# A change to a kernel

A Trainium2 kernel in raw Bass. Each change is traced through the code before it is run; then its result is given, and at the end why.

## The inputs

From the reference program:

~~~python
kernel_name = 'mk_seq_postln_d1_jaxref_r4_ce3286'
_drawn_inputs = setup_inputs
def setup_inputs(seed: int=0):
    np.random.seed(seed)
    _w = jnp.asarray
    def _L0_attn_setup():
        import jax, jax.numpy as jnp
        import numpy as np
        NUM_HEADS = 16
        ENCODER_DIM = 256
        HEAD_DIM = ENCODER_DIM // NUM_HEADS
        BATCH, SEQ_LEN = (2, 512)
        def alibi_slopes(num_heads):
            x = (2.0 ** 8) ** (1.0 / num_heads)
            return jnp.asarray([1.0 / x ** (i + 1) for i in range(num_heads)], dtype=jnp.float32)
        key = jax.random.key(seed)
        ks = jax.random.split(key, 9)
        d = ENCODER_DIM
        s = 0.02
        return {'inputs': jax.random.normal(ks[0], (BATCH, SEQ_LEN, d), dtype=jnp.float32), 'Wq': jax.random.normal(ks[1], (d, d), dtype=jnp.float32) * s, 'bq': jax.random.normal(ks[2], (d,), dtype=jnp.float32) * s, 'Wk': jax.random.normal(ks[3], (d, d), dtype=jnp.float32) * s, 'bk': jax.random.normal(ks[4], (d,), dtype=jnp.float32) * s, 'Wv': jax.random.normal(ks[5], (d, d), dtype=jnp.float32) * s, 'bv': jax.random.normal(ks[6], (d,), dtype=jnp.float32) * s, 'Wo': jax.random.normal(ks[7], (d, d), dtype=jnp.float32) * s, 'bo': jax.random.normal(ks[8], (d,), dtype=jnp.float32) * s}
    _L0_attn_in = _L0_attn_setup()
    def _L0_ffn_setup():
        import jax, jax.numpy as jnp
        import numpy as np
        E = 8
        key = jax.random.key(seed)
        k0, k1, k2, k3 = jax.random.split(key, 4)
        B, S, H, F = (4, 1024, 256, 1024)
        x = jax.random.normal(k0, (B, S, H), jnp.float32)
        Wr = jax.random.normal(k1, (E, H), jnp.float32) * 0.02
        W1 = jax.random.normal(k2, (E, H, F), jnp.float32) * 0.02
        b1 = jnp.zeros((E, F), jnp.float32)
        W2 = jax.random.normal(k3, (E, F, H), jnp.float32) * 0.02
        b2 = jnp.zeros((E, H), jnp.float32)
        return {'x': x, 'Wr': Wr, 'W1': W1, 'b1': b1, 'W2': W2, 'b2': b2}
    _L0_ffn_in = _L0_ffn_setup()
    _d = {'L0_attn_inputs': _L0_attn_in['inputs'], 'L0_attn_Wq': _L0_attn_in['Wq'], 'L0_attn_bq': _L0_attn_in['bq'], 'L0_attn_Wk': _L0_attn_in['Wk'], 'L0_attn_bk': _L0_attn_in['bk'], 'L0_attn_Wv': _L0_attn_in['Wv'], 'L0_attn_bv': _L0_attn_in['bv'], 'L0_attn_Wo': _L0_attn_in['Wo'], 'L0_attn_bo': _L0_attn_in['bo'], 'L0_ffn_Wr': _L0_ffn_in['Wr'], 'L0_ffn_W1': _L0_ffn_in['W1'], 'L0_ffn_b1': _L0_ffn_in['b1'], 'L0_ffn_W2': _L0_ffn_in['W2'], 'L0_ffn_b2': _L0_ffn_in['b2']}
    _x0 = _d['L0_attn_inputs']
    _d['L0_attn_inputs'] = jax.random.normal(jax.random.fold_in(jax.random.key(seed), 1), (16, 512, 256), dtype=_x0.dtype)
    del _x0
    return _d
def setup_inputs(seed=0):
    import zlib
    import numpy as np
    out = dict(_drawn_inputs(seed))
    spreads = {'L0_ffn_b1': (0.0, 0.8), 'L0_ffn_b2': (0.0, 0.601)}
    factors = {'L0_attn_Wq': 8.0,
     'L0_attn_bq': 35.298,
     'L0_attn_Wk': 8.0,
     'L0_attn_bk': 64.0,
     'L0_attn_bv': 8.0,
     'L0_attn_bo': 2.939,
     'L0_ffn_Wr': 8.0,
     'L0_ffn_W1': 3.968,
     'L0_ffn_W2': 3.695}
    for name, (base, spread) in spreads.items():
        noise = np.random.default_rng([zlib.crc32(name.encode()), seed]).standard_normal(out[name].shape)
        drawn = base * np.exp(spread * noise) if base else spread * noise
        out[name] = jnp.asarray(drawn.astype(out[name].dtype))
    for name, factor in factors.items():
        out[name] = (out[name] * factor).astype(out[name].dtype)
    return out
~~~

## The kernel

This version passes the check below. Parts that the changes do not touch are left out, as marked.

~~~python
from contextlib import ExitStack
import concourse.bass as bass
from concourse import mybir
F32 = mybir.dt.float32
F32R = mybir.dt.float32r
ALU = mybir.AluOpType
ACT = mybir.ActivationFunctionType
AX_X = mybir.AxisListType.X
P = 128
BATCH, SEQ, DIM = 16, 512, 256
HEADS, HEAD_DIM = 16, 16
TILES = SEQ // P
CH = DIM // P
GROUPS = HEADS // 4
EXPERTS, HIDDEN = 8, 1024
HC = HIDDEN // P
EPS = 1e-5
QSCALE = HEAD_DIM ** -0.5
HALF = 64
PAIRS = HEADS // 2
Q_HIGH, Q_LOW = (0, 2), (2, 1)
K_HIGH, K_LOW = (1, 2), (0, 1)
ROW_BIAS = 3 * HEAD_DIM
ROW_MAX = ROW_BIAS + 2
ROWS_MAX = ROW_MAX
ROWS_EXP = ROW_MAX + 2
LOADS = 12 * 16
M_LOADS = 4 * 16
STEPS = 64
USES = ((3, "v", 0), (11, "v", 1), (15, "nm", 1), (19, "proj", 0), (27, "proj", 1), (35, "proj", 2), (39, "nm", 0),
        (43, "proj", 3), (51, "wo", 0), (59, "wo", 1))
LATE = ("proj", "wo")
SPLIT_AT = {11: 0, 14: 1}
INVERT_AT = {8: 0, 10: 1, 18: 2, 22: 3}
CTX_HIGH_AT = 37
CTX_LOW_AT = {40: 0, 46: 1}
LN_AT = {54: 0, 62: 1}
NORM_AT = {5: 0, 7: 1}
KEPT = 2
MOVES = 5 * 16
PRESENT = {"proj": (-2, 13), "v": (-1, 14), ("nm", 0): (-1, 14), ("nm", 1): (0, 15),
           "wo": (1, 16)}
FIRST, LAST = -2, BATCH
def within(s, lo, hi):
    return lo <= s <= hi
def uses_of(s):
    return [(u, kind, i) for u, kind, i in USES if within(s, *PRESENT[(kind, i) if kind == "nm" else kind])]
def used(s, kind, i):
    order = [(k, j) for _, k, j in uses_of(s)]
    here = order.index((kind, i)) + 1
    return sum(len(uses_of(r)) for r in range(FIRST, s)) + here
class Linear:
    def __init__(self, pair, step, start):
        self.pair, self.step, self.start = pair, step, start
    def __add__(self, n):
        return Linear(self.pair, self.step, self.start + n)
    def __sub__(self, n):
        return self + -n
    def __mul__(self, n):
        return Linear(self.pair, self.step * n, self.start * n)
def count(x):
    return x.pair * x.step + x.start if isinstance(x, Linear) else x
def wait(eng, semaphore, x):
    if isinstance(x, Linear) or x > 0:
        eng.wait_ge(semaphore, count(x))
def attention(nc, io, y1, q_parts_dram, k_parts_dram, rows_dram, inv_dram):
    with ExitStack() as ctx:
        def sb(name, shape, dt=F32):
            return ctx.enter_context(nc.sbuf_tensor(name, shape, dt))
        def ps(name, shape):
            return ctx.enter_context(nc.psum_tensor(name, shape, F32))
        def sem(name):
            return ctx.enter_context(nc.semaphore(name))
        ident = sb("ident", [P, P])
        w_hi = sb("w_hi", [P, 4, CH, DIM], F32R)
        w_lo = sb("w_lo", [P, 4, CH, DIM], F32R)
        b_qk = sb("b_qk", [P, 2, CH])
        bv = sb("bv", [P, CH])
        bo = sb("bo", [P, DIM])
        xt = sb("xt", [P, CH, SEQ])
        xt_hi = sb("xt_hi", [P, CH, SEQ], F32R)
        xt_lo = sb("xt_lo", [P, CH, SEQ], F32R)
        parts = [sb(f"{n}_parts", [P, 2, CH, SEQ], F32R) for n in "qk"]
        qs = [sb(f"qs{i}", [P, PAIRS, SEQ], F32R) for i in range(2)]
        ks = [sb(f"ks{i}", [P, PAIRS, SEQ], F32R) for i in range(2)]
        vals = [sb(f"vals{i}", [P, TILES, HEADS, 32]) for i in range(2)]
        mx = sb("mx", [P, CH, TILES, 8])
        m_parts = [sb(f"m_parts{f}", [8, 2, SEQ], F32R) for f in range(CH)]
        probs = sb("probs", [P, 8, SEQ])
        ctx_t = sb("ctx_t", [P, KEPT, SEQ])
        ctx_rows = sb("ctx_rows", [P, CH, SEQ])
        sums = sb("sums", [HEADS, SEQ])
        inv = sb("inv", [HEADS, SEQ])
        inv_wide = sb("inv_wide", [P, CH, SEQ])
        ct_hi = sb("ct_hi", [P, CH, SEQ], F32R)
        ct_lo = sb("ct_lo", [P, CH, SEQ], F32R)
        x_res = sb("x_res", [P, TILES, DIM])
        res = sb("res", [P, TILES, DIM])
        stats = sb("stats", [P, TILES, 6])
        moments = sb("moments", [P, TILES, 2])
        rstd = sb("rstd", [P, TILES])
        power = sb("power", [P, TILES])
        normed = sb("normed", [P, TILES, DIM])
        ps_exp = [ps(f"ps_exp{i}", [P, SEQ]) for i in range(2)]
        ps_pv = ps("ps_pv", [P, SEQ])
        ps_max = [ps(f"ps_max{i}", [P, 2, SEQ]) for i in range(2)]
        ps_side = ps("ps_side", [P, SEQ])
        ident_in = sem("ident_in")
        const_in = sem("const_in")
        weight_in = sem("weight_in")
        rows_in = sem("rows_in")
        rows_set = sem("rows_set")
        weight_hi = sem("weight_hi")
        weight_lo = sem("weight_lo")
        cleared = sem("cleared")
        bv_wide = sem("bv_wide")
        bo_full = sem("bo_full")
        bo_ready = sem("bo_ready")
        x_in = sem("x_in")
        xres_in = sem("xres_in")
        xres_ready = sem("xres_ready")
# ... lines 122 to 125 left out
        part_high = sem("part_high")
        ct_high = sem("ct_high")
        nm_high = sem("nm_high")
        ct_low = sem("ct_low")
        ctx_moved = [sem(f"ctx_moved{i}") for i in range(KEPT)]
        inv_done = sem("inv_done")
        inv_saved = sem("inv_saved")
        inv_landed = sem("inv_landed")
        ctx_scaled = sem("ctx_scaled")
        saved = [[sem(f"{n}{f}_saved") for f in range(CH)] for n in "qk"]
        landed = [sem(f"landed{f}") for f in range(CH)]
        max_full = sem("max_full")
        max_read = sem("max_read")
        m_landed = [sem(f"m_landed{f}") for f in range(CH)]
        exp_full = sem("exp_full")
        exp_done = sem("exp_done")
        pv_done = sem("pv_done")
# ... lines 143 to 155 left out
        w_raw = [probs[:, i, :].rearrange("p (c n) -> p c n", c=CH) for i in range(4)]
        bv_cols = inv_wide[:, 0, 0:DIM].rearrange("p (c m) -> p c m", c=CH)
        block = ctx.enter_context(nc.Block())
        def slots(eng, slot):
            for s in range(FIRST, LAST + 2):
                slot(s, s % 2)
        def has_a(s):
            return within(s, -2, BATCH - 3)
        def has_m(s):
            return within(s, -1, BATCH - 2)
        def has_e(s):
            return within(s, 0, BATCH - 1)
        def has_w(s):
            return within(s, 1, BATCH)
        def uses_at(s, u):
            return [(kind, i) for at, kind, i in uses_of(s) if at == u]
        @block.sync
        def _(sync):
# ... lines 174 to 185 left out
            for i in range(2):
                for odd in range(2):
                    row = HALF * odd + ROW_BIAS
                    sync.dma_start(qs[i][row:row + 2].bitcast(F32), rows_dram[2:4, odd]).then_inc(rows_set, 16)
                    sync.dma_start(ks[i][row:row + 4].bitcast(F32), rows_dram[:, odd]).then_inc(rows_set, 16)
            def save(s, f, k):
                a = s + 2
                wait(sync, landed[f], a * LOADS)
                for dram in ((q_parts_dram, k_parts_dram)[k],):
                    for part in range(2):
                        if part == 0:
                            sync.wait_ge(part_high, a * 4 + 2 * f + k + 1)
                        else:
                            sync.wait_ge(side_read, used(s, "proj", 2 * f + k))
                        sync.dma_start(dram[part, 8 * f:8 * f + 8], parts[k][:, part, f, :].bitcast(F32)).then_inc(saved[k][f], 16)
            def load(a, e, f):
                for k, dram, stack, blocks in ((0, q_parts_dram, qs, (Q_HIGH, Q_LOW)), (1, k_parts_dram, ks, (K_HIGH, K_LOW))):
                    sync.wait_ge(saved[k][f], a * 32 + 32)
                    for part in range(2):
                        first, times = blocks[part]
                        for odd in range(2):
                            for again in range(times):
                                row = HALF * odd + (first + again) * HEAD_DIM
                                sync.dma_start(
                                    stack[e][row:row + HEAD_DIM, 4 * f:4 * f + 4, :].bitcast(F32),
                                    dram[part, 8 * f:8 * f + 8].rearrange("(c t) r n -> t r c n", t=2)[odd]
                                    ).then_inc(landed[f], 16)
            def maxima(s, e, f):
                sync.wait_ge(side_read, used(s, "nm", f))
                for odd in range(2):
                    for part in range(2):
                        row = HALF * odd + ROW_MAX + part
                        sync.dma_start(qs[e][row:row + 1, 4 * f:4 * f + 4, :].bitcast(F32),
                                       m_parts[f][4 * odd:4 * odd + 4, part:part + 1, :].bitcast(F32)).then_inc(m_landed[f], 16)
            def move(b, g):
                sync.wait_ge(ctx_kept, b * GROUPS + g + 1)
                wait(sync, ct_low, b * 2)
                for j in range(4):
                    row = (4 * g + j) * HEAD_DIM % P
                    sync.dma_start(ctx_rows[row:row + HEAD_DIM, g // 2, :],
                                   ctx_t[32 * j:32 * j + HEAD_DIM, g % KEPT, :]).then_inc(ctx_moved[g % KEPT], 16)
                sync.dma_start(sums[4 * g:4 * g + 4, :], ctx_t[HEAD_DIM:P:32, g % KEPT, :]).then_inc(ctx_moved[g % KEPT], 16)
            def widen(b):
                sync.wait_ge(inv_done, b * 4 + 4)
                sync.dma_start(inv_dram, inv[:]).then_inc(inv_saved, 16)
                sync.wait_ge(inv_saved, b * 16 + 16)
                for c in range(CH):
                    sync.dma_start(inv_wide[:, c, :], inv_dram[8 * c:8 * c + 8].rearrange("h (a n) -> h a n", a=1).to_broadcast([8, HEAD_DIM, SEQ])
                                   ).then_inc(inv_landed, 16)
            def slot(s, e):
                if has_w(s):
                    if s > 1:
                        sync.wait_ge(side_read, used(s - 1, "wo", 1))
                    sync.dma_start(x_res[:], x_view[s - 1]).then_inc(xres_in, 16)
                    move(s - 1, GROUPS - 1)
                if has_m(s):
                    wait(sync, exp_full, s * STEPS)
                    load(s + 1, 1 - e, 1)
                if has_w(s - 1):
                    sync.wait_ge(ln_done, s * 2 - 2)
                    sync.dma_start(y_view[s - 2], normed[:]).then_inc(y_saved, 16)
                if has_w(s):
                    widen(s - 1)
                if has_e(s):
                    maxima(s, e, 1)
                if has_a(s):
                    sync.wait_ge(xt_low, s * 2 + 6)
                    if s + 3 < BATCH:
                        sync.dma_start(xt[:], xt_view[s + 3]).then_inc(x_in, 16)
                    save(s, 0, 0)
                if has_e(s):
                    move(s, 0)
                if has_a(s):
                    save(s, 0, 1)
                if has_e(s):
                    move(s, 1)
                if has_a(s):
                    wait(sync, exp_full, s * STEPS + STEPS // 2)
                    load(s + 2, e, 0)
                if has_m(s):
                    maxima(s, 1 - e, 0)
                if has_e(s):
                    move(s, 2)
                if has_a(s):
                    save(s, 1, 0)
                    save(s, 1, 1)
            slots(sync, slot)
            sync.wait_ge(y_saved, BATCH * 16)
        @block.tensor
        def _(pe):
            pe.wait_ge(ident_in, 16)
            def three_products(out, pairs):
                n = len(pairs)
                for i, (l_hi, l_lo, r_hi, r_lo) in enumerate(pairs):
                    nc.tensor.matmul(out, l_hi, r_hi, start=i == 0, stop=False)
                    nc.tensor.matmul(out, l_hi, r_lo, start=False, stop=False)
                    last = nc.tensor.matmul(out, l_lo, r_hi, start=False, stop=i == n - 1)
                return last
            def scores_for_exp(b, e, u):
                tick, j = u // 4, u % 4
                head, kt = 4 * (tick // 4) + j, tick % 4
                c, low = head // 2, HALF * (head % 2)
                if u % (STEPS // 2) == 0:
                    pe.wait_ge(m_landed[u // (STEPS // 2)], b * M_LOADS + M_LOADS)
                wait(pe, exp_done, b * STEPS + u - 1)
                nc.tensor.matmul(ps_exp[u % 2][:], ks[e][low:low + ROWS_EXP, c, kt * P:(kt + 1) * P],
                                 qs[e][low:low + ROWS_EXP, c, :], start=True, stop=True).then_inc(exp_full, 1)
            def probs_times_values(b, e, tick):
                g, kt = tick // 4, tick % 4
                if kt == 0:
                    wait(pe, ctx_kept, b * GROUPS + g)
                pe.wait_ge(exp_done, b * STEPS + 4 * tick + 4)
                for j in range(4):
                    last = nc.tensor.matmul(ps_pv[32 * j:32 * j + 32, :], vals[e][:, kt, 4 * g + j, :],
                                            probs[:, 4 * (tick % 2) + j, :], start=kt == 0, stop=kt == 3)
                last.then_inc(pv_done, 1)
            def scores_for_max(a, e, n):
                c, qt = n // TILES, n % TILES
                if n % 16 == 0:
                    pe.wait_ge(landed[n // 16], a * LOADS + LOADS)
                wait(pe, max_read, a * 32 + n - 1)
                for odd in (1, 0):
                    low = HALF * odd
                    last = nc.tensor.matmul(ps_max[n % 2][:, odd, :], qs[e][low:low + ROWS_MAX, c, qt * P:(qt + 1) * P],
                                            ks[e][low:low + ROWS_MAX, c, :], start=True, stop=True)
                last.then_inc(max_full, 1)
            def fill(kind, i, s):
                wait(pe, side_read, used(s, kind, i) - 1)
                if kind == "proj":
                    if s == FIRST and i == 0:
# ... lines 316 to 326 left out
                if kind == "wo":
                    pe.wait_ge(ct_low, s * 2)
                    for h in range(2):
                        t = slice((2 * i + h) * P, (2 * i + h + 1) * P)
                        last = three_products(ps_side[:, h * DIM:(h + 1) * DIM], [
                            (ct_hi[:, c, t], ct_lo[:, c, t], w_hi[:, 3, c], w_lo[:, 3, c]) for c in range(CH)])
                if kind == "nm":
                    pe.wait_ge(max_read, (s if i else s + 1) * 32 + 16 + 16 * i)
# ... lines 335 to 337 left out
            def values_bias():
                pe.wait_ge(bv_wide, CH)
                pe.wait_ge(weight_in, 16 * 4)
                for c in range(CH):
                    last = nc.tensor.matmul(ps_pv[:, 0:DIM], bv_cols[:, c], w_raw[3][:, c], start=c == 0, stop=c == CH - 1)
                last.then_inc(bo_full, 1)
            def slot(s, e):
# ... lines 345 to 347 left out
                if s == 0:
                    pe.wait_ge(bo_ready, 1)
                    pe.wait_ge(cleared, 4)
                for u in range(STEPS):
                    if has_e(s):
                        scores_for_exp(s, e, u)
                    if u % 4 == 1:
                        if u > 1 and has_e(s):
                            probs_times_values(s, e, u // 4 - 1)
                        if u == 1 and has_w(s):
                            probs_times_values(s - 1, 1 - e, 15)
                    if u % 2 == 0 and has_m(s):
                        scores_for_max(s + 1, 1 - e, u // 2)
                    for kind, i in uses_at(s, u):
                        fill(kind, i, s)
            slots(pe, slot)
        @block.scalar
        def _(act):
            act.wait_ge(const_in, 16 * 7)
            act.wait_ge(weight_hi, 5)
            def exponential(b, e, u):
                tick = u // 4
                if u % 4 == 0:
                    wait(act, pv_done, b * 16 + tick - 1)
                act.wait_ge(exp_full, b * STEPS + u + 1)
                nc.scalar.activation(probs[:, u % 8, :], ps_exp[u % 2][:], ACT.Exp).then_inc(exp_done, 1)
            def keep_context(b, s, g):
                act.wait_ge(pv_done, b * 16 + 4 * g + 4)
                wait(act, ctx_moved[g % KEPT], (b * GROUPS + g) // KEPT * MOVES)
                nc.scalar.activation(ctx_t[:, g % KEPT, :], ps_pv[:], ACT.Copy).then_inc(ctx_kept, 1)
            def context_high(s):
                act.wait_ge(ctx_scaled, s)
                if s > 1:
                    act.wait_ge(side_full, used(s - 1, "wo", 1))
                nc.scalar.activation(ct_hi[:], ctx_rows[:], ACT.Copy).then_inc(ct_high, 1)
            def input_high(i, s):
                if i == 0:
                    act.wait_ge(x_in, s * 16 + 48)
                    if has_m(s):
                        act.wait_ge(side_full, used(s, "v", 1))
                nc.scalar.activation(xt_hi[:, i], xt[:, i], ACT.Copy).then_inc(xt_high, 1)
            def read(kind, i, s, e):
                act.wait_ge(side_full, used(s, kind, i))
                if kind == "proj":
                    k, f = i % 2, i // 2
                    wait(act, saved[k][f], s * 32 + 64)
                    nc.scalar.activation(parts[k][:, 0, f, :], ps_side[:], ACT.Identity,
                                         bias=b_qk[:, k, f:f + 1]).then_inc(part_high, 1)
                if kind == "v":
                    if i == 0:
                        wait(act, pv_done, s * 16)
                    nc.scalar.activation(vals[1 - e][:, 2 * i:2 * i + 2, :, 0:HEAD_DIM],
                                         ps_side[:].rearrange("p (t h d) -> p t h d", t=2, h=HEADS), ACT.Copy).then_inc(side_read, 1)
                if kind == "nm":
                    wait(act, m_landed[i], (s if i else s + 1) * M_LOADS)
                    nc.scalar.activation(m_parts[i][:, 0, :], ps_side[0:8, :], ACT.Copy, scale=-1.0).then_inc(nm_high, 1)
            def slot(s, e):
                if s == -1:
                    act.wait_ge(cleared, 4)
                for u in range(STEPS):
                    if has_e(s):
                        exponential(s, e, u)
                        if u % 16 == 2 and u > 16:
                            keep_context(s, s, u // 16 - 1)
                    if u == 2 and has_w(s):
                        keep_context(s - 1, s, GROUPS - 1)
                    for kind, i in uses_at(s, u):
                        if kind in ("proj", "v", "nm"):
                            read(kind, i, s, e)
                    if u == CTX_HIGH_AT and has_w(s):
                        context_high(s)
                    if u in SPLIT_AT and has_a(s):
                        input_high(SPLIT_AT[u], s)
            slots(act, slot)
        @block.vector
        def _(dve):
# ... lines 424 to 426 left out
            for i in range(2):
                nc.vector.memset(vals[i][:, :, :, HEAD_DIM:HEAD_DIM + 1], 1.0).then_inc(cleared, 1)
            dve.wait_ge(weight_in, 16 * 4)
            for i in range(4):
                scale = QSCALE if i == 0 else 1.0
                nc.vector.tensor_scalar(w_hi[:, i], w_raw[i], scale, None, ALU.mult).then_inc(weight_hi, 1)
                dve.wait_ge(weight_hi, i + 1)
                nc.vector.scalar_tensor_tensor(out=w_lo[:, i], in0=w_raw[i], scalar=scale, in1=w_hi[:, i].bitcast(F32),
                                               op0=ALU.mult, op1=ALU.subtract).then_inc(weight_lo, 1)
            dve.wait_ge(const_in, 16 * 7)
            nc.vector.tensor_scalar(b_qk[:, 0], b_qk[:, 0], QSCALE, None, ALU.mult).then_inc(weight_hi, 1)
            for c in range(CH):
                nc.vector.tensor_copy(bv_cols[:, c], bv[:, c:c + 1].to_broadcast([P, P])).then_inc(bv_wide, 1)
            dve.wait_ge(weight_hi, 5)
            def row_max(a, n):
                c, qt = n // TILES, n % TILES
                dve.wait_ge(max_full, a * 32 + n + 1)
                nc.vector.tensor_reduce(mx[:, c // 4, qt, :].rearrange("p (o c) -> p o c", o=2)[:, :, c % 4:c % 4 + 1],
                                        ps_max[n % 2][:], AX_X, ALU.max).then_inc(max_read, 1)
            def read(kind, i, s, e):
                if kind == "proj":
                    k, f = i % 2, i // 2
                    dve.wait_ge(part_high, s * 4 + 8 + i + 1)
                    nc.vector.scalar_tensor_tensor(out=parts[k][:, 1, f, :], in0=ps_side[:], scalar=b_qk[:, k, f:f + 1],
                                                   in1=parts[k][:, 0, f, :].bitcast(F32), op0=ALU.add, op1=ALU.subtract).then_inc(side_read, 1)
                if kind == "wo":
                    dve.wait_ge(side_full, used(s, kind, i))
                    if i == 0:
                        dve.wait_ge(xres_ready, s)
                        wait(dve, ln_done, (s - 1) * 2)
                    nc.vector.tensor_tensor(res[:, 2 * i:2 * i + 2, :], ps_side[:].rearrange("p (t d) -> p t d", t=2),
                                            x_res[:, 2 * i:2 * i + 2, :], ALU.add).then_inc(side_read, 1)
                if kind == "nm":
                    b = s if i else s + 1
                    dve.wait_ge(nm_high, s * 2 + 1 + (1 if i else 2))
                    nc.vector.scalar_tensor_tensor(out=m_parts[i][:, 1, :], in0=ps_side[0:8, :], scalar=-1.0, in1=m_parts[i][:, 0, :].bitcast(F32),
                                                   op0=ALU.mult, op1=ALU.subtract).then_inc(side_read, 1)
            def invert(i, s):
                if i == 0:
                    for r in range(KEPT):
                        dve.wait_ge(ctx_moved[r], s * GROUPS // KEPT * MOVES)
                    wait(dve, inv_saved, (s - 1) * 16)
                q = slice(i * P, (i + 1) * P)
                nc.vector.reciprocal(inv[:, q], sums[:, q]).then_inc(inv_done, 1)
            def context_low(i, s):
                dve.wait_ge(ct_high, s)
                nc.vector.tensor_tensor(ct_lo[:, i], ctx_rows[:, i], ct_hi[:, i].bitcast(F32), ALU.subtract).then_inc(ct_low, 1)
            def input_low(i, s):
                dve.wait_ge(xt_high, s * 2 + 4 + i + 1)
                nc.vector.tensor_tensor(xt_lo[:, i], xt[:, i], xt_hi[:, i].bitcast(F32), ALU.subtract).then_inc(xt_low, 1)
            def statistics(i, s):
                w = s - 1
                dve.wait_ge(side_read, used(s, "wo", i))
                for t in (2 * i, 2 * i + 1):
                    nc.vector.bn_stats(stats[:, t, :], res[:, t, :]).then_inc(ln_stats, 1)
                for t in (2 * i, 2 * i + 1):
                    dve.wait_ge(ln_stats, w * TILES + t + 1)
                    dve.sem_inc(dve_through)
                    nc.vector.bn_aggr(moments[:, t, :], stats[:, t, :]).then_inc(ln_moments, 1)
            def normalise(i, s):
                w = s - 1
                if i == 0:
                    dve.wait_ge(ln_rstd, w * 2 + 2)
                    wait(dve, y_saved, w * 16)
                for t in (2 * i, 2 * i + 1):
                    last = nc.vector.tensor_scalar(normed[:, t, :], res[:, t, :], moments[:, t, 0:1], rstd[:, t:t + 1],
                                                   ALU.subtract, ALU.mult)
                last.then_inc(ln_done, 1)
            def slot(s, e):
                if s == -1:
                    dve.wait_ge(bo_full, 1)
                    nc.vector.tensor_tensor(bo[:], ps_pv[:, 0:DIM], bo[:], ALU.add).then_inc(bo_ready, 1)
                for u in range(STEPS):
                    if u % 2 == 0 and has_m(s):
                        row_max(s + 1, u // 2)
                    for kind, i in uses_at(s, u - 1):
                        if kind in LATE:
                            read(kind, i, s, e)
                    for kind, i in uses_at(s, u):
                        if kind not in LATE and kind != "v":
                            read(kind, i, s, e)
                    if u in INVERT_AT and has_w(s):
                        invert(INVERT_AT[u], s)
                    if u in CTX_LOW_AT and has_w(s):
                        context_low(CTX_LOW_AT[u], s)
                    if u in NORM_AT and has_w(s - 1):
                        normalise(NORM_AT[u], s - 1)
                    if u - 1 in SPLIT_AT and has_a(s):
                        input_low(SPLIT_AT[u - 1], s)
                    if u in LN_AT and has_w(s):
                        statistics(LN_AT[u], s)
            slots(dve, slot)
        @block.gpsimd
        def _(pool):
            nc.gpsimd.memset(power[:], -0.5).then_inc(power_set, 1)
            pool.wait_ge(bo_ready, 1)
            pool.wait_ge(power_set, 1)
            def slot(s, e):
                if not has_w(s):
                    return
                w = s - 1
                pool.wait_ge(xres_in, w * 16 + 16)
                nc.gpsimd.tensor_tensor(x_res[:], x_res[:], bo[:].rearrange("p (a d) -> p a d", a=1).to_broadcast([P, TILES, DIM]),
                                        ALU.add).then_inc(xres_ready, 1)
                pool.wait_ge(inv_landed, w * 32 + 32)
                nc.gpsimd.tensor_tensor(ctx_rows[:], ctx_rows[:], inv_wide[:], ALU.mult).then_inc(ctx_scaled, 1)
                pool.wait_ge(ln_moments, w * TILES + TILES)
                pool.sem_inc(pool_through)
                nc.gpsimd.tensor_scalar(rstd[:].rearrange("p (t a) -> p t a", a=1), moments[:, :, 1:2], EPS, None, ALU.add).then_inc(ln_rstd, 1)
                pool.wait_ge(ln_rstd, w * 2 + 1)
                nc.gpsimd.tensor_tensor(rstd[:], rstd[:], power[:], ALU.pow).then_inc(ln_rstd, 1)
            slots(pool, slot)
SECOND_BEHIND = ((2,), (), (3,), (4,), (), (5,), (), (6, 7))
EPILOGUE_BEHIND = (3, 5, 7)
def feed_forward(nc, io, y1, out):
    with ExitStack() as ctx:
        def sb(name, shape, dt=F32):
            return ctx.enter_context(nc.sbuf_tensor(name, shape, dt))
        def ps(name, shape):
            return ctx.enter_context(nc.psum_tensor(name, shape, F32))
        def sem(name):
            return ctx.enter_context(nc.semaphore(name))
        ident = sb("f_ident", [P, P])
        w1_raw = sb("w1_raw", [P, CH, HIDDEN])
        w2_raw = sb("w2_raw", [P, HC, DIM])
        w1_hi = sb("w1_hi", [P, CH, HIDDEN], F32R)
        w1_lo = sb("w1_lo", [P, CH, HIDDEN], F32R)
        w2_hi = sb("w2_hi", [P, HC, DIM], F32R)
        w2_lo = sb("w2_lo", [P, HC, DIM], F32R)
        wr_raw = sb("wr_raw", [EXPERTS, DIM])
        wr = sb("wr", [P, CH, 2, EXPERTS], F32R)
        b1_raw = sb("b1_raw", [HC, P])
        b1 = sb("b1", [P, HC])
        b2 = sb("b2", [P, DIM])
        y_turn = [sb(f"rows_to_turn{i}", [P, TILES, DIM]) for i in range(2)]
# ... lines 562 to 571 left out
        total = sb("total", [P, TILES])
        inv = sb("f_inv", [P, TILES])
        gate = [sb(f"gate{i}", [P, TILES]) for i in range(2)]
        ffn = sb("ffn", [P, TILES, DIM])
# ... lines 576 to 626 left out
        def slots(eng, slot):
            slot(-1, 1, True, False)
            slot(0, 0, True, True)
            with eng.Fori(0, (BATCH - 2) // 2) as pair:
                slot(Linear(pair, 2, 1), 1, True, True)
                slot(Linear(pair, 2, 2), 0, True, True)
            slot(BATCH - 1, 1, False, True)
        @block.sync
        def _(sync):
# ... lines 636 to 643 left out
            def slot(s, e, has_n, has_f):
                if has_n:
                    if has_f:
                        wait(sync, gated, s * TILES)
                    sync.dma_start(y_res[1 - e][:], y_view[count(s + 1)]).then_inc(y_res_in[1 - e], 16)
                    sync.wait_ge(t_full, count(s * CH + 2 * CH))
                    sync.dma_start(y_turn[1 - e][:], y_view[count(s + 3) % BATCH]).then_inc(y_turn_in[1 - e], 16)
                if has_f and not (isinstance(s, int) and s == 0):
                    store(s - 1)
            def store(w):
                sync.wait_ge(ln_done, count(w + 1))
                sync.dma_start(out_view[count(w)], normed[:]).then_inc(out_saved, 16)
# ... lines 656 to 659 left out
        def _(pe):
# ... lines 661 to 667 left out
            def turn_rows(n, e, c):
                if c == 0:
                    pe.wait_ge(y_turn_in[1 - e], count(n * 8 + (16 - 8 * (1 - e))))
                wait(pe, t_read, n * 2 + c - 1)
                for t in range(TILES):
                    last = nc.tensor.transpose(ps_t[c][:, t * P:(t + 1) * P], y_turn[1 - e][:, t, c * P:(c + 1) * P], ident[:])
                last.then_inc(t_full, 1)
            def router(n, t):
                if t == 0:
                    pe.wait_ge(t_read, count(n * 2 + 2))
                    wait(pe, r_step, n * 6 - 5)
                    pe.wait_ge(wr_low, 1)
                ts = slice(t * P, (t + 1) * P)
                for c in range(CH):
                    nc.tensor.matmul(ps_r[:, t].rearrange("p k x -> p (k x)"), yt_hi[:, c, ts], wr[:, c].rearrange("p k x -> p (k x)"),
                                     start=c == 0, stop=False)
                    last = nc.tensor.matmul(ps_r[:, t, 0], yt_lo[:, c, ts], wr[:, c, 0], start=False, stop=c == CH - 1)
                if t == TILES - 1:
                    last.then_inc(r_full, 1)
            def first_product(n, i):
                wait(pe, f1_act, n * HC + i - 1)
                if i == 0:
                    pe.wait_ge(t_read, count(n * 2 + 2))
                    pe.wait_ge(w1_low, 1)
                k = 0
                for c in range(CH):
                    for l, r in ((w1_hi, yt_hi), (w1_hi, yt_lo), (w1_lo, yt_hi)):
                        last = nc.tensor.matmul(ps_1[i % 2][:], l[:, c, i * P:(i + 1) * P], r[:, c, :], start=k == 0, stop=k == 5)
                        k += 1
                last.then_inc(f1_full, 1)
            def second_product(s, e, i):
# ... lines 699 to 704 left out
                if i % 2 == 0:
                    wait(pe, f2_read, s * TILES + t - 1)
                for c in range(4 * (i % 2), 4 * (i % 2) + 4):
                    for l, r in ((h_hi, w2_hi), (h_hi, w2_lo), (h_lo, w2_hi)):
# ... lines 709 to 729 left out
        def _(act):
            act.wait_ge(w1_in, 16)
            nc.scalar.activation(w1_hi[:], w1_raw[:], ACT.Copy).then_inc(w1_high, 1)
            act.wait_ge(b1_ready, 1)
            def slot(s, e, has_n, has_f):
# ... lines 735 to 737 left out
                for c in range(CH):
                    act.wait_ge(t_full, count(n * 2 + c + 1))
                    nc.scalar.activation(yt_hi[:, c], ps_t[c][:], ACT.Copy).then_inc(t_high, 1)
                for i in range(HC):
                    act.wait_ge(f1_full, count(n * HC + i + 1))
                    wait(act, h_low[i % 2], n * 4 + i // 2 - 1)
                    nc.scalar.activation(act_out[:, i % 4, :], ps_1[i % 2][:], ACT.Gelu, bias=b1[:, i:i + 1]).then_inc(f1_act, 1)
                act.wait_ge(r_step, count(n * 6 + 3))
# ... lines 746 to 748 left out
        def _(dve):
# ... lines 750 to 754 left out
            dve.wait_ge(wr_high, 1)
            nc.vector.tensor_tensor(wr[:, :, 1], turned, wr[:, :, 0].bitcast(F32), ALU.subtract).then_inc(wr_low, 1)
            dve.wait_ge(w1_high, 1)
            nc.vector.tensor_tensor(w1_lo[:], w1_raw[:], w1_hi[:].bitcast(F32), ALU.subtract).then_inc(w1_low, 1)
            def column(x):
                return x.rearrange("p (t a) -> p t a", a=1)
            def epilogue(s, e, t):
# ... lines 762 to 765 left out
                dve.wait_ge(f2_read, count(s * TILES + t + 1))
                wait(dve, ln_done, s)
                if t == 0:
                    dve.wait_ge(y_res_in[e], count(s * 8 + (16 - 8 * e)))
                nc.vector.scalar_tensor_tensor(out=res[:, t, :], in0=ffn[:, t, :], scalar=gate[e][:, t:t + 1], in1=y_res[e][:, t, :],
                                               op0=ALU.mult, op1=ALU.add).then_inc(gated, 1)
                dve.wait_ge(gated, count(s * TILES + t + 1))
                nc.vector.bn_stats(stats[:, t, :], res[:, t, :]).then_inc(ln_stats, 1)
# ... lines 774 to 776 left out
            def normalise(w):
                if isinstance(w, int) and w < 0:
                    return
                wait(dve, out_saved, w * 16)
                for t in range(TILES):
                    last = nc.vector.tensor_scalar(normed[:, t, :], res[:, t, :], moments[:, t, 0:1], rstd[:, t:t + 1],
                                                   ALU.subtract, ALU.mult)
                last.then_inc(ln_done, 1)
            def gates(s, e):
                dve.wait_ge(r_exp, count(s + 1))
                nc.vector.tensor_reduce(column(total[:]), expd[:], AX_X, ALU.add).then_inc(r_step, 1)
                dve.wait_ge(r_step, count(s * 6 + 4))
                nc.vector.reciprocal(inv[:], total[:]).then_inc(r_step, 1)
                dve.wait_ge(r_step, count(s * 6 + 5))
                nc.vector.tensor_tensor(column(gate[e][:]), expd[:, :, last_expert:EXPERTS], column(inv[:]),
                                        ALU.mult).then_inc(r_step, 1)
                dve.wait_ge(r_step, count(s * 6 + 6))
            def slot(s, e, has_n, has_f):
                n = s + 1
                if has_n:
                    for c in range(CH):
                        dve.wait_ge(t_high, count(n * 2 + c + 1))
                        nc.vector.tensor_tensor(yt_lo[:, c], ps_t[c][:], yt_hi[:, c].bitcast(F32), ALU.subtract).then_inc(t_read, 1)
                if not has_f:
                    dve.wait_ge(w2_in, 16)
                    nc.vector.tensor_copy(w2_hi[:], w2_raw[:]).then_inc(w2_high, 1)
                if has_f:
                    wait(dve, ln_rstd, s * 2)
                    normalise(s - 1)
                    gates(s, e)
                    epilogue(s, e, 0)
                for i in range(HC):
                    if has_n:
                        dve.wait_ge(f1_act, count(n * HC + i + 1))
                        nc.vector.tensor_copy(h_hi[1 - e][:, i, :], act_out[:, i % 4, :]).then_inc(h_high, 1)
                        if i % 2:
                            dve.wait_ge(h_high, count(n * HC + i + 1))
                            nc.vector.tensor_tensor(h_lo[1 - e][:, i, :], act_out[:, i % 4, :], h_hi[1 - e][:, i, :].bitcast(F32),
                                                    ALU.subtract).then_inc(h_low[1], 1)
                    if has_n and i == HC - 1:
                        dve.wait_ge(r_full, count(n + 1))
# ... lines 818 to 822 left out
                        nc.vector.tensor_tensor(shifted[:], logits[:], column(top[:]).to_broadcast([P, TILES, EXPERTS]),
                                                ALU.subtract).then_inc(r_step, 1)
                    if has_f and i in EPILOGUE_BEHIND:
                        epilogue(s, e, EPILOGUE_BEHIND.index(i) + 1)
            slots(dve, slot)
            dve.wait_ge(ln_rstd, BATCH * 2)
            normalise(BATCH - 1)
        @block.gpsimd
        def _(pool):
            nc.gpsimd.memset(power[:], -0.5).then_inc(power_set, 1)
            pool.wait_ge(power_set, 1)
            pool.wait_ge(w2_high, 1)
            nc.gpsimd.tensor_tensor(w2_lo[:], w2_raw[:], w2_hi[:].bitcast(F32), ALU.subtract).then_inc(w2_low, 1)
            def slot(s, e, has_n, has_f):
                n = s + 1
                if has_n:
                    for i in range(0, HC, 2):
                        pool.wait_ge(h_high, count(n * HC + i + 1))
                        nc.gpsimd.tensor_tensor(h_lo[1 - e][:, i, :], act_out[:, i % 4, :], h_hi[1 - e][:, i, :].bitcast(F32),
                                                ALU.subtract).then_inc(h_low[0], 1)
                if has_f:
                    pool.wait_ge(ln_moments, count(s * TILES + TILES))
                    pool.sem_inc(pool_through)
                    nc.gpsimd.tensor_scalar(rstd[:].rearrange("p (t a) -> p t a", a=1), moments[:, :, 1:2], EPS, None, ALU.add).then_inc(ln_rstd, 1)
                    pool.wait_ge(ln_rstd, count(s * 2 + 1))
                    nc.gpsimd.tensor_tensor(rstd[:], rstd[:], power[:], ALU.pow).then_inc(ln_rstd, 1)
            slots(pool, slot)
def build(nc, io, out):
    y1 = nc.dram_tensor("attn_out", [BATCH, SEQ, DIM], F32, kind="Internal").ap()
    q_parts = nc.dram_tensor("q_parts_dram", [2, HEADS, HEAD_DIM, SEQ], F32, kind="Internal").ap()
    k_parts = nc.dram_tensor("k_parts_dram", [2, HEADS, HEAD_DIM, SEQ], F32, kind="Internal").ap()
    rows = nc.dram_tensor("rows_dram", [4, 2, PAIRS, SEQ], F32, kind="Internal").ap()
    inv = nc.dram_tensor("inv_dram", [HEADS, SEQ], F32, kind="Internal").ap()
    attention(nc, io, y1, q_parts, k_parts, rows, inv)
    feed_forward(nc, io, y1, out)
_INS = ['L0_attn_inputs', 'L0_attn_Wq', 'L0_attn_bq', 'L0_attn_Wk', 'L0_attn_bk', 'L0_attn_Wv', 'L0_attn_bv',
        'L0_attn_Wo', 'L0_attn_bo', 'L0_ffn_Wr', 'L0_ffn_W1', 'L0_ffn_b1', 'L0_ffn_W2', 'L0_ffn_b2']
def constants():
    import numpy as np
    base = (2.0 ** 8) ** (1.0 / HEADS)
    slopes = np.asarray([1.0 / base ** (i + 1) for i in range(HEADS)], np.float32)
    bias = slopes[:, None] * np.arange(SEQ, dtype=np.float32)[None, :]
    upper = bias.view(np.uint32) & np.uint32(0xFFFFF000)
    ones = np.ones_like(bias)
    parts = np.stack([upper.view(np.float32), bias - upper.view(np.float32), ones, ones])
    rows = np.ascontiguousarray(parts.reshape(4, PAIRS, 2, SEQ).transpose(0, 2, 1, 3))
    return {"identity": np.eye(P, dtype=np.float32), "rows": rows}
def kernel(**inputs):
# ... lines 871 to 877 left out
    for name, a in [(n, inputs[n]) for n in _INS] + [("inputs_turned", turned)] + list(constants().items()):
        a = np.ascontiguousarray(a)
        arrays[f"in_{name}"] = a
        io[name] = nc.dram_tensor(f"in_{name}", a.shape, mybir.dt.from_np(a.dtype), kind="ExternalInput").ap()
    out = nc.dram_tensor("out", (BATCH, SEQ, DIM), F32, kind="ExternalOutput").ap()
# ... lines 883 to 886 left out
~~~

## The check

Each version is built for the chip and then run in the instruction-level simulator with its race detector on. The run must end, and the outputs must be finite and agree with the reference within bounds. A version can fail by a data race, a semaphore race, a deadlock, NaN or inf, wrong values, a read of memory that it has not written, or a refusal by the build. The simulator fills memory that was never written with NaN and refuses most reads of bytes that still belong to an earlier tile. The race detector takes semaphore waits and drains, with what follows from them, as order. Queue order serves between TensorE's matmuls and transposes, except in the row-tile case below; on another engine it does not order a compute instruction's write after an earlier compute instruction's read, whatever the distance. It also counts as data races, when nothing orders them, two engines on one PSUM bank and 32-partition quadrant, reads included; two matmuls from different row tiles of one tiling mode into one bank and quadrant; and two Pool instructions in which different Q7 cores both read or both write the same 16 partitions, the cores being counted from each operand's start partition. A wait on an engine's compute instruction covers its earlier compute instructions. Most reads of SBUF or PSUM bytes last written under another tensor's name are refused, padding included.

## Change 1, to the kernel above

~~~diff
--- before.py
+++ after.py
@@ -88,8 +88,8 @@
         m_parts = [sb(f"m_parts{f}", [8, 2, SEQ], F32R) for f in range(CH)]
         probs = sb("probs", [P, 8, SEQ])
         ctx_t = sb("ctx_t", [P, KEPT, SEQ])
-        ctx_rows = sb("ctx_rows", [P, CH, SEQ])
-        sums = sb("sums", [HEADS, SEQ])
+        ctx_rows = [sb(f"ctx_rows{i}", [P, CH, SEQ]) for i in range(2)]
+        sums = [sb(f"sums{i}", [HEADS, SEQ]) for i in range(2)]
         inv = sb("inv", [HEADS, SEQ])
         inv_wide = sb("inv_wide", [P, CH, SEQ])
         ct_hi = sb("ct_hi", [P, CH, SEQ], F32R)
@@ -219,12 +219,12 @@
                                        m_parts[f][4 * odd:4 * odd + 4, part:part + 1, :].bitcast(F32)).then_inc(m_landed[f], 16)
             def move(b, g):
                 sync.wait_ge(ctx_kept, b * GROUPS + g + 1)
-                wait(sync, ct_low, b * 2)
+                wait(sync, ct_low, (b - 1) * 2)
                 for j in range(4):
                     row = (4 * g + j) * HEAD_DIM % P
-                    sync.dma_start(ctx_rows[row:row + HEAD_DIM, g // 2, :],
+                    sync.dma_start(ctx_rows[b % 2][row:row + HEAD_DIM, g // 2, :],
                                    ctx_t[32 * j:32 * j + HEAD_DIM, g % KEPT, :]).then_inc(ctx_moved[g % KEPT], 16)
-                sync.dma_start(sums[4 * g:4 * g + 4, :], ctx_t[HEAD_DIM:P:32, g % KEPT, :]).then_inc(ctx_moved[g % KEPT], 16)
+                sync.dma_start(sums[b % 2][4 * g:4 * g + 4, :], ctx_t[HEAD_DIM:P:32, g % KEPT, :]).then_inc(ctx_moved[g % KEPT], 16)
             def widen(b):
                 sync.wait_ge(inv_done, b * 4 + 4)
                 sync.dma_start(inv_dram, inv[:]).then_inc(inv_saved, 16)
@@ -244,31 +244,31 @@
                 if has_w(s - 1):
                     sync.wait_ge(ln_done, s * 2 - 2)
                     sync.dma_start(y_view[s - 2], normed[:]).then_inc(y_saved, 16)
-                if has_w(s):
-                    widen(s - 1)
-                if has_e(s):
-                    maxima(s, e, 1)
                 if has_a(s):
                     sync.wait_ge(xt_low, s * 2 + 6)
                     if s + 3 < BATCH:
                         sync.dma_start(xt[:], xt_view[s + 3]).then_inc(x_in, 16)
-                    save(s, 0, 0)
                 if has_e(s):
+                    maxima(s, e, 1)
                     move(s, 0)
                 if has_a(s):
+                    save(s, 0, 0)
+                if has_w(s):
+                    widen(s - 1)
+                if has_a(s):
                     save(s, 0, 1)
+                    wait(sync, exp_full, s * STEPS + STEPS // 2)
+                    load(s + 2, e, 0)
                 if has_e(s):
                     move(s, 1)
                 if has_a(s):
-                    wait(sync, exp_full, s * STEPS + STEPS // 2)
-                    load(s + 2, e, 0)
+                    save(s, 1, 0)
                 if has_m(s):
                     maxima(s, 1 - e, 0)
+                if has_a(s):
+                    save(s, 1, 1)
                 if has_e(s):
                     move(s, 2)
-                if has_a(s):
-                    save(s, 1, 0)
-                    save(s, 1, 1)
             slots(sync, slot)
             sync.wait_ge(y_saved, BATCH * 16)
         @block.tensor
@@ -379,7 +379,7 @@
                 act.wait_ge(ctx_scaled, s)
                 if s > 1:
                     act.wait_ge(side_full, used(s - 1, "wo", 1))
-                nc.scalar.activation(ct_hi[:], ctx_rows[:], ACT.Copy).then_inc(ct_high, 1)
+                nc.scalar.activation(ct_hi[:], ctx_rows[1 - s % 2][:], ACT.Copy).then_inc(ct_high, 1)
             def input_high(i, s):
                 if i == 0:
                     act.wait_ge(x_in, s * 16 + 48)
@@ -467,10 +467,10 @@
                         dve.wait_ge(ctx_moved[r], s * GROUPS // KEPT * MOVES)
                     wait(dve, inv_saved, (s - 1) * 16)
                 q = slice(i * P, (i + 1) * P)
-                nc.vector.reciprocal(inv[:, q], sums[:, q]).then_inc(inv_done, 1)
+                nc.vector.reciprocal(inv[:, q], sums[1 - s % 2][:, q]).then_inc(inv_done, 1)
             def context_low(i, s):
                 dve.wait_ge(ct_high, s)
-                nc.vector.tensor_tensor(ct_lo[:, i], ctx_rows[:, i], ct_hi[:, i].bitcast(F32), ALU.subtract).then_inc(ct_low, 1)
+                nc.vector.tensor_tensor(ct_lo[:, i], ctx_rows[1 - s % 2][:, i], ct_hi[:, i].bitcast(F32), ALU.subtract).then_inc(ct_low, 1)
             def input_low(i, s):
                 dve.wait_ge(xt_high, s * 2 + 4 + i + 1)
                 nc.vector.tensor_tensor(xt_lo[:, i], xt[:, i], xt_hi[:, i].bitcast(F32), ALU.subtract).then_inc(xt_low, 1)
@@ -529,7 +529,7 @@
                 nc.gpsimd.tensor_tensor(x_res[:], x_res[:], bo[:].rearrange("p (a d) -> p a d", a=1).to_broadcast([P, TILES, DIM]),
                                         ALU.add).then_inc(xres_ready, 1)
                 pool.wait_ge(inv_landed, w * 32 + 32)
-                nc.gpsimd.tensor_tensor(ctx_rows[:], ctx_rows[:], inv_wide[:], ALU.mult).then_inc(ctx_scaled, 1)
+                nc.gpsimd.tensor_tensor(ctx_rows[w % 2][:], ctx_rows[w % 2][:], inv_wide[:], ALU.mult).then_inc(ctx_scaled, 1)
                 pool.wait_ge(ln_moments, w * TILES + TILES)
                 pool.sem_inc(pool_through)
                 nc.gpsimd.tensor_scalar(rstd[:].rearrange("p (t a) -> p t a", a=1), moments[:, :, 1:2], EPS, None, ALU.add).then_inc(ln_rstd, 1)
~~~

### Trace

1. Hunks in order.
   - `ctx_rows` and `sums` become lists of two tensors, `[128,2,512]` and `[16,512]` F32.
   - `move`: the `ct_low` threshold drops from `b * 2` to `(b - 1) * 2`; destinations are indexed by `b % 2`.
   - The sync `slot` is reordered: `widen`, `maxima`, `save`, `load` and `move` shift. Among the semaphores concerned are inv_done, inv_saved, inv_landed, m_landed, saved, landed, ctx_moved and x_in.
   - `context_high`, `invert` and `context_low` index `1 - s % 2`.
   - The Pool multiply indexes `w % 2`.

2. Space. Attention bytes per partition before: w_hi, w_lo and ident 16896; biases 1048; xt group 12288; parts 16384; qs and ks 65536; vals 16384; mx 256; m_parts 8192; probs 16384; ctx_t 4096; ctx_rows 4096; sums and inv 4096; inv_wide 4096; ct 8192; x_res and res 8192; small ones 160; normed 4096. The sum is 190392. Added are 4096 + 2048, giving 196536. The Trainium skill's SBUF page gives about 208 KiB usable (212992), so this fits.

3. Parity. In slot s the finishing batch is w = s-1. For s=1, `1 - s % 2` is 0 and w%2 is 0. For s=2 it is 1 and w is 1. For s=16 it is 1 and w=15 gives 1. Act, DVE, Pool and the move DMAs agree.

4. Is every byte written before it is read? For g=0..3, `row` starts at 0, 64, 0, 64 in chunks 0,0,1,1, and j adds 16 rows, so all 128 rows of both chunks are filled. `sums[b % 2][4 * g:4 * g + 4]` fills 16 rows. `invert` waits for both `ctx_moved[r]` at `s * GROUPS // KEPT * MOVES` = 160s. Batches 0..s-1 each give two moves of 80 per r, so every move of w has landed. The Pool multiply follows through inv_done, inv_saved and inv_landed.

5. Does the weaker `ct_low` wait protect reuse? move(b,g) overwrites set b%2, last used by batch b-2. `(b - 1) * 2` means context_low of batches 0..b-2 is complete. For b=2 the value is 2, batch 0's two increments; for b=15 it is 28, through batch 13. For b=0 and 1 the wait is skipped and the sets are fresh. context_low waited ct_high, which waited ctx_scaled, so Act and Pool accesses are covered. The DVE read of `sums` in `invert` precedes context_low on its queue, and a wait on an engine's compute instruction covers its earlier compute instructions.

6. Can the earlier move(s,0) feed the ctx_moved wait meant for batch s-1? move(s,0) needs `ctx_kept` 4s+1, and keep_context(s, s, 0) first waits ctx_moved[0] at (4s)//2*80 = 160s. move(s,1) needs keep_context g=1, which waits ctx_moved[1] at (4s+1)//2*80 = 160s. Both thresholds are therefore met by the older DMAs alone before newer increments start, and so no substitution occurs. Within a batch, g=2 waits (4b+2)//2*80, the full previous count on the same semaphore; g=3 does likewise.

7. What else did the old `ct_low` wait order? It stood before `widen` and protected `inv_wide` from overwriting under Pool's read, and `inv_dram` under sync's DMA reads. For s up to 15, move(s,0) still precedes widen(s-1) and waits ct_low (s-1)*2. At s=16 there is no move(16,0), and move(15,3) waits only 28. Is inv_wide of batch 14 still being read when widen(15) writes? widen(15) waits `inv_done` at 64, incremented by DVE in slot 16, after slot 15's context_low on that queue. That one waited `ct_high` 15, and Act waited `ctx_scaled` 15, which is Pool's multiply of batch 14. Pool itself had waited inv_landed 15*32, so the DMA reads of inv_dram had ended as well. The chain holds without the removed threshold.

8. `inv` reuse: `wait(dve, inv_saved, (s - 1) * 16)` is unchanged. Slot 1 has threshold 0 and slot 2 has 16, met by widen(0). For `bv_cols` inside inv_wide, PE's read is closed by `dve.wait_ge(bo_full, 1)` before any inv_done.

9. Moved xt load: xt_low `s * 2 + 6` is 2 at s=-2 and 32 at s=13. DVE's splits are done, and they followed Act's `xt_high`, so both readers of xt are covered. The wait travels with the DMA.

10. Moved `load(s + 2, e, 0)`. It writes pairs 0..3 of qs[e] and ks[e]. Exp steps u<32 cover heads 0..7, pairs 0..3, and the wait `s * STEPS + STEPS // 2` goes with it. It needs saved[0][0] and saved[1][0] at (s+2)*32+32, and both save(s,0,0) and save(s,0,1) precede it. Each save waits landed[0] at (s+2)*192, so older loads cannot be mistaken for newer ones and q/k DRAM reuse is ordered. save(s,1,·) waits landed[1] at (s+2)*192, through batch s+1, issued at the top of the slot.

11. Moved `maxima`. f=1 writes qs[e] rows 50, 51, 114 and 115 of pairs 4..7; the older readers are exp steps of s-2, earlier on PE than the nm matmul behind side_read. f=0 writes qs[1-e] pairs 0..3, last read by exp of s-1, also before slot s's nm fill. `load` touches rows 0..47 and 64..111 only. Act's wait on m_landed before rewriting m_parts is untouched.

12. Deadlock, middle slot s=5, sync order against engine steps:
   - move(4,3): Act u=2. load(6,0,1): exp_full 320, already due. The y store: ln_done 8, DVE u=7.
   - xt: DVE u=15. maxima 1: u=15. move(5,0): keep at u=18, ct_low 8 from slot 4.
   - save(5,0,0): u=19 to 20. widen(4): inv_done 20, DVE u=22.
   - save(5,0,1): u=27. load: exp u=31. move(5,1): u=34. save(5,1,0): u=35. maxima 0: u=39. save(5,1,1): u=43. move(5,2): u=50.

   Does an engine need widen before sync can reach it? The first such place is `context_high` at u=37 on Act, which needs ctx_scaled; everything ahead of widen comes from u≤22. After widen, sync's waits up to u=35 precede u=37 on Act and PE, and DVE's first context_low is u=40. PE at u=32 needs m_landed[1] and landed[1], both issued earlier; at u=0 of the next slot it needs m_landed[0] from maxima 0 of this slot. DVE `invert` at u=8 needs move(4,3), ahead of every wait above u=2. No cycle appears.

13. Ends. Slot -2: xt, saves 0,0 and 0,1, load(0,0,0), saves 1,0 and 1,1. Slot -1 adds load(0,0,1) and maxima 0, whose nm 0 exists from -1. Slot 0: move(0,0) precedes any widen, and has_w is false. Slot 14 has no saves; slot 15 runs the x_res load, move(14,3), the y store, maxima 1, move 0, widen(14), move 1, move 2. Slot 16: the x_res load, move(15,3), store, widen(15). Slot 17: the final store. All producers exist: nm 1 for 0..15, nm 0 for -1..14.

14. Legality. The Pool multiply keeps SBUF operands with the same partitions, and `reciprocal` stays on 16 partitions. The left-out lines (preambles, parts of `fill` and `slot`, feed-forward parts) are not judged.

15. Weighing. No fault was found. The riskiest access is widen(15) over `inv_wide` in slot 16, closed by `sync.wait_ge(inv_done, b * 4 + 4)` behind DVE's `dve.wait_ge(ct_high, s)`. Next is the earlier overwrite in move, closed by `(b - 1) * 2` with two sets. The forecast is a pass.

Verdict before the run: it passes the check (chance of passing: 93 in 100).

### Result

The version passed the check. It also gave the right result on a Trainium2 chip.

## Why change 1 passed

A near version failed with a data race:

~~~text
RaceCondition: Single-core race (core 0)
WRITE(sums) without proper synchronization with prior op READ(sums) which is DVE instruction #117, but this WRITE is only synchronized with DVE instructions through #114. The current op is SDMA packets on HWDGE queue of SP (qSPDynamicHW) engines 0,1,2,3 (#163 on engine 0).
Prior Instruction I-11401 : DVE Reciprocal out=[dt.float32@inv_set+256:[[512, 16], [1, 128]]] in=[dt.float32@sums_set+256:[[512, 16], [1, 128]]]  update:S[inv_done]++1
[cut]
~~~

From that version to this one:

~~~diff
--- before.py
+++ after.py
@@ -90,5 +90,5 @@
         ctx_t = sb("ctx_t", [P, KEPT, SEQ])
         ctx_rows = [sb(f"ctx_rows{i}", [P, CH, SEQ]) for i in range(2)]
-        sums = sb("sums", [HEADS, SEQ])
+        sums = [sb(f"sums{i}", [HEADS, SEQ]) for i in range(2)]
         inv = sb("inv", [HEADS, SEQ])
         inv_wide = sb("inv_wide", [P, CH, SEQ])
@@ -225,5 +225,5 @@
                     sync.dma_start(ctx_rows[b % 2][row:row + HEAD_DIM, g // 2, :],
                                    ctx_t[32 * j:32 * j + HEAD_DIM, g % KEPT, :]).then_inc(ctx_moved[g % KEPT], 16)
-                sync.dma_start(sums[4 * g:4 * g + 4, :], ctx_t[HEAD_DIM:P:32, g % KEPT, :]).then_inc(ctx_moved[g % KEPT], 16)
+                sync.dma_start(sums[b % 2][4 * g:4 * g + 4, :], ctx_t[HEAD_DIM:P:32, g % KEPT, :]).then_inc(ctx_moved[g % KEPT], 16)
             def widen(b):
                 sync.wait_ge(inv_done, b * 4 + 4)
@@ -468,5 +468,5 @@
                     wait(dve, inv_saved, (s - 1) * 16)
                 q = slice(i * P, (i + 1) * P)
-                nc.vector.reciprocal(inv[:, q], sums[:, q]).then_inc(inv_done, 1)
+                nc.vector.reciprocal(inv[:, q], sums[1 - s % 2][:, q]).then_inc(inv_done, 1)
             def context_low(i, s):
                 dve.wait_ge(ct_high, s)
~~~

The easiest place to break was `move(s, 0)`, which now runs ahead of `widen(s - 1)`. It no longer follows `sync.wait_ge(inv_done, b * 4 + 4)`, and its `ct_low` threshold fell to `(b - 1) * 2`. In the kernel before the change both waits, the second at `b * 2`, stood between the reciprocals of batch s-1 and the first write of batch s to `sums`.

In the near version `sums` is still one tensor. `move(s, 0)` needs context group 0, kept at u=18, while `INVERT_AT` places `invert` at u = 8, 10, 18 and 22. The message shows this: a DVE Reciprocal, #117, reads `sums_set+256`, likely the third slice at u=18, and the SP DMA is synchronized with DVE only through #114.

Here `sums[b % 2]` and `sums[1 - s % 2]` put the write and those reads in different tensors. The set being overwritten was last read for batch b-2. `wait(sync, ct_low, (b - 1) * 2)` covers that, because `context_low` of b-2 follows its reciprocals on DVE and, by the rule the check states, a wait on an engine's compute instruction covers its earlier compute instructions. The same wait, through `ct_high` and `ctx_scaled`, covers the Act and Pool accesses to `ctx_rows[b % 2]`.

The trace in hindsight. The forecast was right. Step 5 decided it: two sets plus `(b - 1) * 2`, with the `sums` reads covered as earlier DVE work. Step 15 ranked `widen(15)` first and this overwrite second, while the near version failed on the overwrite of `sums`.
False in step 12: "save(5,0,1): u=27", "save(5,1,0): u=35" and "save(5,1,1): u=43". Each second part waits for `side_read`, and DVE reads `proj` through `LATE` one step later, at 28, 36 and 44. No cycle follows, since `widen` is already issued.
The other counts recompute, among them 190392, 196536, 160s, 28 and 64. The run settles the deadlock doubt of step 12 and the end slots of step 13 for the simulator; the chip run gave the right result.

To carry over. When a DMA overwrite is moved ahead of a block whose wait also protected its destination, list every reader of each tensor it writes, small side outputs such as `sums` included, and check that the weakened wait or a second set covers each one.
